# A change to a kernel

A Trainium2 kernel in raw Bass. Each change is traced through the code before it is run; then its result is given, and at the end why.

## The inputs

From the reference program:

~~~python
kernel_name = 'mk_decoder_postln_d2_seqx_r8_4c479e'
~~~

The reference program's inputs, by name, type and shape:

~~~text
x: float32 [16, 128, 256]
ctx_2048: float32 [16, 128, 256]
L0_attn_Wq: float32 [256, 256]
L0_attn_bq: float32 [256]
L0_attn_Wk: float32 [256, 256]
L0_attn_bk: float32 [256]
L0_attn_Wv: float32 [256, 256]
L0_attn_bv: float32 [256]
L0_attn_Wo: float32 [256, 256]
L0_attn_bo: float32 [256]
L0_xattn_gamma: float32 []
L0_ffn_w_gate: float32 [1024, 256]
L0_ffn_w_up: float32 [1024, 256]
L0_ffn_w_down: float32 [256, 1024]
L1_attn_q_a_w: float32 [256, 192]
L1_attn_q_a_ln_w: float32 [192]
L1_attn_q_b_w: float32 [192, 3072]
L1_attn_kv_a_w: float32 [256, 1088]
L1_attn_kv_a_ln_w: float32 [64]
L1_attn_kv_b_w: float32 [64, 4096]
L1_attn_o_w: float32 [2048, 256]
L1_ffn_router_w: float32 [8, 256]
L1_ffn_shared_gate: float32 [176, 256]
L1_ffn_shared_up: float32 [176, 256]
L1_ffn_shared_down: float32 [256, 176]
L1_ffn_w_gate: float32 [8, 176, 256]
L1_ffn_w_up: float32 [8, 176, 256]
L1_ffn_w_down: float32 [8, 256, 176]
~~~

## The kernel

This version passes the check below. Parts that the changes do not touch are left out, as marked.

~~~python
from contextlib import ExitStack
import numpy as np
from concourse import mybir
F32 = mybir.dt.float32
BF16 = mybir.dt.bfloat16
I32 = mybir.dt.int32
ALU = mybir.AluOpType
ACT = mybir.ActivationFunctionType
AX = mybir.AxisListType
B, S, D = 16, 128, 256
PAIRS = B // 2
KC = D // 128
# ... lines 13 to 17 left out
HD = 16
# ... lines 19 to 32 left out
def pool_copy(pool, sh, to, x, rows=slice(0, 128)):
# ... lines 34 to 49 left out
        def sb(name, shape, dt):
            return ctx.enter_context(nc.sbuf_tensor(name, shape, dt))
        self.ident = sb("ident", [128, 128], F32)
# ... lines 53 to 57 left out
        self.one = sb("one", [128, 1], F32)
# ... lines 59 to 64 left out
        self.q_w = sb("q_w", [128, 2, 16, 128], F32)
# ... lines 66 to 99 left out
def fill_stack(act, stack, terms, sem):
    if terms == Q_TERMS:
        act.activation(stack[:, 1:3, :], stack[:, 0:1, :].to_broadcast([128, 2, D]), ACT.Copy)
        act.activation(stack[:, 4, :], stack[:, 3, :], ACT.Copy).then_inc(sem, 1)
    else:
        act.activation(stack[:, 3:5, :], stack[:, 0:2, :], ACT.Copy)
        act.activation(stack[:, 5, :], stack[:, 0, :], ACT.Copy).then_inc(sem, 1)
# ... lines 107 to 116 left out
def cross_attention(nc, sh, name, x_in, q_stack, x_out, ctx_t_in, gamma_in=None):
    H, SCALE = 8, float(HD) ** -0.5
    with ExitStack() as ctx:
        def sb(what, shape, dt):
            return ctx.enter_context(nc.sbuf_tensor(f"{name}_{what}", shape, dt))
# ... lines 122 to 128 left out
        XR = [sb(f"xr{u}", [S, D], F32) for u in range(2)]
# ... lines 130 to 143 left out
        p_s = [pb(f"p_s{n}", [128, 2, 256], F32) for n in range(2)]
# ... lines 145 to 151 left out
        xr_loaded = [sem(f"xr_loaded{u}") for u in range(2)]
        const_ready = sem("const_ready")
# ... lines 154 to 180 left out
        def _(sp):
# ... lines 182 to 191 left out
            sp.dma_start(XR[0][:, :], x_in[0]).then_inc(xr_loaded[0], 16)
# ... lines 193 to 195 left out
            def pair(i):
                for u in range(2):
# ... lines 198 to 201 left out
                    if follow(i, u):
                        wait(sp, ln_steps, 3 * (b - 1) + 1)
                        sp.dma_start(XR[1 - u][:, :], x_in[b + 1]).then_inc(xr_loaded[1 - u], 16)
# ... lines 205 to 217 left out
        def _(pe):
            def scores(i, u, h):
# ... lines 220 to 223 left out
                for qc in range(2):
                    last = pe.matmul(p_s[h % 2][:, qc, :], QS[u][:, h, 128 * qc:128 * qc + 128],
# ... lines 226 to 256 left out
            def turn_out(b):
                pe.wait_ge(out_copied, b + 1)
                wait(pe, norm_steps, 2 * b)
                for qc in range(2):
                    for g in range(2):
                        last = pe.transpose(p_t[:, qc, g].rearrange("p h c -> p (h c)"),
                                            OT[:, g, 128 * qc:128 * qc + 128], sh.ident[:, :])
                last.then_inc(out_turned, 1)
            def turn_back(b):
                pe.wait_ge(norm_steps, 2 * b + 2)
                wait(pe, ln_steps, 3 * (b - 1) + 1)
                for qc in range(2):
                    last = pe.transpose(p_r[:, 128 * qc:128 * qc + 128], RN[:, qc, :], sh.ident[:, :])
# ... lines 270 to 298 left out
        def _(dve):
            def maxima(i, u, h):
# ... lines 301 to 303 left out
                dve.tensor_reduce(NM[u][:, h, :], p_s[h % 2][:, :, :], AX.X, ALU.max,
                                  negate=True).then_inc(max_done, 1)
            def divide(b):
# ... lines 307 to 312 left out
                for qc in range(2):
                    heads = slice(H * qc, H * qc + H)
                    last = dve.tensor_tensor(RN[:, qc, :].rearrange("p (c h) -> p h c", h=H),
                                             turned[:, heads, 0:HD],
                                             broadcast_inner(RD[:, heads], HD), ALU.mult)
                last.then_inc(norm_steps, 1)
            def residual(b, u, i):
                dve.wait_ge(ret_ready, b + 1)
                dve.wait_ge(xr_loaded[u], 16 * (i + 1))
                wait(dve, xn_done, b)
                dve.scalar_tensor_tensor(Y[:, :], p_r[:, 0:D], gamma[:, 0:1], XR[u][:, :],
                                         ALU.mult, ALU.add).then_inc(ln_steps, 1)
# ... lines 325 to 331 left out
            def normalise(b, u, i):
                dve.wait_ge(rstd_steps, 2 * b + 2)
                wait(dve, xn_stored[u], 16 * i)
                dve.tensor_scalar(XN[u][:, :], Y[:, :], MV[:, 0:1], RS[:, 1:2], ALU.subtract,
                                  ALU.mult).then_inc(xn_done, 1)
# ... lines 337 to 363 left out
        def _(pool):
            pool.memset(MP[:, :, :, :], 0.0).then_inc(const_ready, 1)
            for u in range(2):
                pool.memset(VA[u][:, :, :, HD:HD + 1], 1.0).then_inc(const_ready, 1)
                pool.memset(VA[u][:, :, :, HD + 1:32], 0.0).then_inc(const_ready, 1)
            pool.wait_ge(const_ready, 5)
# ... lines 370 to 410 left out
        def _(act):
            def copy_max(i, u, g):
# ... lines 413 to 415 left out
                act.activation(MT[:, g, :], p_m[:, g, :], ACT.Copy).then_inc(mt_copied, 1)
            def exps(i, u, h):
# ... lines 418 to 420 left out
                act.activation(PT[h % 2][:, :, :], p_e[h % 2][:, :, :], ACT.Exp,
                               scale=SCALE).then_inc(exp_done, 1)
            def copy_out(b):
                act.wait_ge(pv_done, H * (b + 1))
                wait(act, out_turned, b)
                act.activation(OT[:, :, :], p_o[:, :, :], ACT.Copy).then_inc(out_copied, 1)
# ... lines 427 to 441 left out
def set_constants(nc, sh, ctx, block, const_set):
    plain_qk = ctx.enter_context(nc.sbuf_tensor("plain_qk", [128, 128], BF16))
    plain_kq = ctx.enter_context(nc.sbuf_tensor("plain_kq", [128, 128], BF16))
    @block.gpsimd
    def _(pool):
        for tile in (sh.ident, sh.identb, plain_qk, plain_kq):
            pool.memset(tile[:, :], 0.0).then_inc(const_set, 1)
        pool.memset(sh.row_of[:, :, :], 0.0).then_inc(const_set, 1)
        for tile, value in ((sh.minus_half, -0.5), (sh.ln_eps, LN_EPS), (sh.rms_eps, RMS_EPS), (sh.one, 1.0)):
            pool.memset(tile[:, :], value).then_inc(const_set, 1)
        pool.wait_ge(const_set, 9)
        def select(n, tile, op, fill, pattern, channel):
            pool.affine_select(out=tile, in_=tile, compare_op=op, fill=fill, base=0, pattern=pattern,
                               channel_multiplier=channel).then_inc(const_set, 1)
            pool.wait_ge(const_set, 9 + n)
        select(1, sh.ident[:, :], ALU.not_equal, 1.0, [[-1, 128]], 1)
        select(2, sh.identb[:, :], ALU.not_equal, 1.0, [[-1, 128]], 1)
        for p in range(3):
            select(3 + p, sh.row_of[32 * p:32 * p + 16, :, :], ALU.not_equal, 1.0, [[-1, 16], [0, 128]], 1)
# ... lines 461 to 468 stand in the diff
    @block.scalar
    def _(act):
        act.wait_ge(const_set, CONSTANTS)
# ... lines 472 to 479 left out
def prepare(nc, sh, ctx_in, x_t_in, weights_in, biases_in, bv_in, mx_in, absorb_in, experts_in):
    with ExitStack() as ctx:
        sem = stage_semaphores(nc, ctx, "prep_")
        const_set = sem("const_set")
        block = ctx.enter_context(nc.Block())
        plain = set_constants(nc, sh, ctx, block, const_set)
# ... lines 486 to 488 left out
        mx_dve, mx_pool, mx_pe, mx_act = mx_weights(sh, const_set, mx)
# ... lines 490 to 497 left out
        store_masks(nc, sh, block, sem, const_set, plain)
def split_inputs(nc, sh, ctx, block, sem, ctx_in, x_t_in, weights_in, biases_in, bv_in, weights_work):
    def sb(name, shape, dt):
        return ctx.enter_context(nc.sbuf_tensor(f"qkv_{name}", shape, dt))
# ... lines 502 to 625 left out
def load_weights(pool, sh, a, mx, mx_in, absorb_in):
# ... lines 627 to 630 left out
    pool.dma_start(a.QN[:, :, :], q_b_nope_t.rearrange("h p q -> p h q")).then_inc(a.loaded, 16)
# ... lines 632 to 646 left out
def self_attention(nc, sh, x_in, x_out, q_out, w_out_in, b_out_in):
    G, SCALE = 4, float(HD) ** -0.5
    with ExitStack() as ctx:
        def sb(what, shape, dt):
            return ctx.enter_context(nc.sbuf_tensor(f"sa_{what}", shape, dt))
# ... lines 652 to 660 left out
        XR = [sb(f"xr{u}", [S, D], F32) for u in range(2)]
# ... lines 662 to 670 left out
        AT = sb("at", [128, KC, S], F32)
# ... lines 672 to 678 left out
        p_s = [pb(f"p_s{n}", [128, 4, 128], F32) for n in range(2)]
# ... lines 680 to 687 left out
        xr_loaded = [sem(f"xr_loaded{u}") for u in range(2)]
        const_ready = sem("const_ready")
# ... lines 690 to 715 left out
        def is_first(b):
            return isinstance(b, int) and b == 0
# ... lines 718 to 722 left out
        def _(sp):
# ... lines 724 to 733 left out
            sp.dma_start(XR[0][:, :], x_in[0]).then_inc(xr_loaded[0], 16)
# ... lines 735 to 739 left out
            def pair(i):
                for u in range(2):
# ... lines 742 to 745 left out
                    if follow(i, u):
                        wait(sp, xb_done, b)
                        sp.dma_start(XR[1 - u][:, :], x_in[b + 1]).then_inc(xr_loaded[1 - u], 16)
# ... lines 749 to 761 left out
        def _(pe):
# ... lines 763 to 766 left out
            def scores(i, u, g):
# ... lines 768 to 771 left out
                pe.matmul(p_s[g % 2][:, :, :], sh.identb[:, :], sh.mask_qk[:, :, :], start=True, stop=False,
                          skip_group_check=True)
                for j, (h, c) in enumerate(heads(g)):
                    last = pe.matmul(p_s[g % 2][:, j, :], QS[u][:, h, tok(c)], KS[u][:, h, tok(c)],
# ... lines 776 to 805 left out
            def turn_out(b):
                pe.wait_ge(out_copied, b + 1)
                wait(pe, norm_steps, 2 * b)
                for g in range(G):
                    last = pe.transpose(p_t[:, g].rearrange("p h c -> p (h c)"), OT[:, g, :], sh.ident[:, :])
# ... lines 811 to 853 left out
        def _(dve):
# ... lines 855 to 885 left out
            def normalise(b, u, i):
                dve.wait_ge(rstd_steps, 2 * b + 2)
                wait(dve, xn_stored[u], 16 * STORES * i)
                dve.tensor_scalar(XN[u][:, :], Y[:, :], MV[:, 0:1], RS[:, 1:2], ALU.subtract,
                                  ALU.mult).then_inc(xn_done, 1)
# ... lines 891 to 913 left out
        def _(pool):
            pool.memset(MP[:, :, :], 0.0).then_inc(const_ready, 1)
            for u in range(2):
                pool.memset(VA[u][:, :, HD:HD + 1], 1.0).then_inc(const_ready, 1)
                pool.memset(VA[u][:, :, HD + 1:32], 0.0).then_inc(const_ready, 1)
            pool.wait_ge(const_ready, 5)
# ... lines 920 to 937 left out
            def add_bias(b, i, u):
                pool.wait_ge(xr_loaded[u], 16 * (i + 1))
                wait(pool, ln_steps, 3 * (b - 1) + 1)
                pool.tensor_tensor(XB[:, :], XR[u][:, :], BO[:, :], ALU.add).then_inc(xb_done, 1)
# ... lines 942 to 978 left out
        def _(act):
            def copy_max(i, u, half):
# ... lines 981 to 983 left out
                act.activation(MT[:, half, :], p_m[:, half, 0:128], ACT.Copy).then_inc(mt_copied, 1)
            def exps(i, u, g):
# ... lines 986 to 988 left out
                act.activation(PT[g % 2][:, :, :], p_e[g % 2][:, :, :], ACT.Exp, scale=SCALE).then_inc(exp_done, 1)
            def copy_out(b):
                act.wait_ge(pv_done, G * (b + 1))
                wait(act, out_turned, b)
                act.activation(OT[:, :, :], p_o[:, :, :], ACT.Copy).then_inc(out_copied, 1)
            def copy_heads(b):
                act.wait_ge(heads_turned, b + 1)
                wait(act, ret_ready, b)
                act.activation(AT[:, :, :], p_r[:, 0, :].rearrange("p (c s) -> p c s", c=KC), ACT.Copy).then_inc(heads_copied, 1)
# ... lines 998 to 1057 left out
        def sb(name, shape, dt):
            return ctx.enter_context(nc.sbuf_tensor(f"mxw_{name}", shape, dt))
# ... lines 1060 to 1069 left out
def mx_weights(sh, const_set, mx):
# ... lines 1071 to 1088 left out
    def turn(pe):
        pe.wait_ge(const_set, CONSTANTS)
# ... lines 1091 to 1096 left out
    def copy(act):
        for m, (_, _, to) in enumerate(banks):
# ... lines 1099 to 1102 left out
            act.activation(to, source, ACT.Copy).then_inc(mx.turned_copied, 1)
    return quantize, scale, turn, copy
def mx_feed_forward(nc, sh, x_in, x_out):
    with ExitStack() as ctx:
        def sb(name, shape, dt):
            return ctx.enter_context(nc.sbuf_tensor(f"mx_{name}", shape, dt))
# ... lines 1109 to 1118 left out
        XR = [sb(f"xr{u}", [S, D], F32) for u in range(2)]
# ... lines 1120 to 1128 left out
        p_x = pb("p_x", [128, KC, S], BF16)
# ... lines 1130 to 1132 left out
        xr_loaded = [sem(f"xr_loaded{u}") for u in range(2)]
# ... lines 1134 to 1143 left out
        inner_copied = sem("inner_copied")
# ... lines 1145 to 1153 left out
        def is_first(b):
            return isinstance(b, int) and b == 0
# ... lines 1156 to 1166 left out
        def _(sp):
            for u in range(2):
                sp.dma_start(XQ[u][:, :], x_in[u]).then_inc(xq_loaded[u], 16)
            sp.dma_start(XR[0][:, :], x_in[0]).then_inc(xr_loaded[0], 16)
            for u in range(2):
                sp.wait_ge(x_steps, MX_STEPS * (u + 1))
                sp.dma_start(XQ[u][:, :], x_in[u + 2]).then_inc(xq_loaded[u], 16)
# ... lines 1174 to 1176 left out
            def pair(i):
                for u in range(2):
                    b = 2 * i + u
                    if follow(i, u):
                        wait(sp, ln_steps, 3 * (b - 1) + 1)
                        sp.dma_start(XR[1 - u][:, :], x_in[b + 1]).then_inc(xr_loaded[1 - u], 16)
                    if has_older(b):
                        store(b - 2, u)
                    if not (isinstance(i, int) and i >= PAIRS - 2):
                        sp.wait_ge(x_scaled, b + 3)
                        sp.dma_start(XQ[u][:, :], x_in[b + 4]).then_inc(xq_loaded[u], 16)
# ... lines 1188 to 1197 left out
        def _(pe):
            def gate_up(i, u):
# ... lines 1200 to 1202 left out
                for c in range(KC):
                    last = pe.transpose(p_x[:, c, :], QX[u][:, 128 * c:128 * c + 128], sh.identb[:, :])
                last.then_inc(x_turned, 1)
                pe.wait_ge(x_copied, b + 1)
                for f in range(2):
                    wait(pe, inner_done, 2 * (b - 1) + f + 1)
                    for bank, w in ((p_gate[f], sh.w_gate), (p_up[f], sh.w_up)):
                        for c in range(KC):
                            last = pe.matmul(bank[:, :], QXT[u][:, c, :], w[:, c, HALF * f:HALF * (f + 1)],
                                             start=(c == 0), stop=(c == KC - 1))
                    last.then_inc(gate_up_ready, 1)
            def down(i, u):
                b = 2 * i + u
                for f in range(2):
                    pe.wait_ge(inner_scaled, 2 * b + f + 1)
                    wait(pe, inner_copied, 2 * (b - 1) + f + 1)
# ... lines 1219 to 1222 left out
                for f in range(2):
                    pe.wait_ge(inner_copied, 2 * b + f + 1)
# ... lines 1225 to 1236 left out
        def _(act):
            def copy_x(b, u):
                wait(act, x_turned, b + 1)
                wait(act, gate_up_ready, 2 * (b - 1))
                act.activation(QXT[u][:, :, :], p_x[:, :, :], ACT.Copy).then_inc(x_copied, 1)
# ... lines 1242 to 1246 left out
            def copy_inner(b):
                for f in range(2):
                    wait(act, inner_turned, 2 * b + f + 1)
                    wait(act, down_ready, b)
                    act.activation(QIT[f][:, :, :], p_i[f][:, :, :], ACT.Copy).then_inc(inner_copied, 1)
# ... lines 1252 to 1261 left out
        def _(dve):
# ... lines 1263 to 1267 left out
            def residual(b, u, i):
                dve.wait_ge(down_ready, b + 1)
                dve.wait_ge(xr_loaded[u], 16 * (i + 1))
                wait(dve, xn_done, b)
                dve.tensor_tensor(Y[:, :], p_d[:, :], XR[u][:, :], ALU.add).then_inc(ln_steps, 1)
# ... lines 1273 to 1279 left out
            def normalise(b, u, i):
                dve.wait_ge(rstd_steps, 2 * b + 2)
                wait(dve, xn_stored[u], 16 * i)
                dve.tensor_scalar(XN[u][:, :], Y[:, :], MV[:, 0:1], RS[:, 1:2], ALU.subtract,
                                  ALU.mult).then_inc(xn_done, 1)
            def inner(b):
                for f in range(2):
                    wait(dve, silu_done, 2 * b + f + 1)
                    wait(dve, inner_steps, steps_before(b))
                    dve.tensor_tensor(IN[f][:, :], p_up[f][:, :], SG[f][:, :], ALU.mult).then_inc(inner_done, 1)
# ... lines 1290 to 1303 left out
            def pair(i):
                for u in range(2):
# ... lines 1306 to 1310 left out
                    if not is_first(b):
# ... lines 1312 to 1317 left out
        def _(pool):
# ... lines 1319 to 1339 left out
            def pair(i):
                for u in range(2):
# ... lines 1342 to 1345 left out
                    if not is_first(b):
# ... lines 1347 to 1349 left out
LATENT, ROPE, NOPE, V_HEAD, Q_LORA = 64, 64, 128, 128, 192
L1_HEADS = 16
class AbsorbedWeights:
    def __init__(self, nc, ctx, sem):
        def sb(name, shape):
            return ctx.enter_context(nc.sbuf_tensor(f"ab_{name}", shape, F32))
        self.QN = sb("qn", [128, L1_HEADS, Q_LORA])
# ... lines 1357 to 1361 left out
        self.banks = [ctx.enter_context(nc.psum_tensor(f"ab_p{n}", [128, 512], F32)) for n in range(3)]
# ... lines 1363 to 1366 left out
def absorb_weights(sh, a):
    rows = (slice(0, 128), slice(0, 64))
    def multiply(pe):
        pe.wait_ge(a.loaded, 16 * ABSORB_LOADS)
        for m in range(8):
            bank = a.banks[m % 3]
            wait(pe, a.placed, m - 2)
            if m < 4:
                half, c = m // 2, m % 2
                for k in range(8):
                    h = 8 * half + k
                    last = pe.matmul(bank[rows[c], 64 * k:64 * k + 64], a.QN[:, h, 128 * c:min(128 * c + 128, Q_LORA)],
                                     a.KT[:, h, :], start=True, stop=True)
            else:
                for k in range(2):
                    for odd in range(2):
                        h = 4 * (m - 4) + 2 * k + odd
                        last = pe.matmul(bank[64 * odd:64 * odd + 64, D * k:D * k + D], a.VT[:, h, :], a.OW[:, h, :],
                                         start=True, stop=True)
            last.then_inc(a.ready, 1)
    def place(act):
        act.wait_ge(a.loaded, 16 * ABSORB_LOADS)
        for odd in range(2):
            for c in range(2):
                to = sh.q_w[rows[c], c].rearrange("p (h o) c -> p h o c", o=2)[:, :, odd, 64 * odd:64 * odd + 64]
                act.activation(to, a.QR[rows[c], c].rearrange("p (h o) c -> p h o c", o=2)[:, :, odd, :],
                               ACT.Copy, scale=a.LN[rows[c], c:c + 1]).then_inc(a.rope_placed, 1)
        for m in range(8):
            act.wait_ge(a.ready, m + 1)
            bank = a.banks[m % 3]
            if m < 4:
                half, c = m // 2, m % 2
                for odd in range(2):
                    to = sh.q_w[rows[c], c, 8 * half:8 * half + 8].rearrange("p (h o) c -> p h o c", o=2)
                    source = bank[rows[c], :].rearrange("p (h o l) -> p h o l", o=2, l=LATENT)
                    last = act.activation(to[:, :, odd, 64 * (1 - odd):64 * (1 - odd) + 64], source[:, :, odd, :],
                                          ACT.Copy, scale=a.LN[rows[c], c:c + 1])
            else:
                last = act.activation(sh.vo_w[:, 2 * (m - 4):2 * (m - 4) + 2, :],
                                      bank[:, :].rearrange("p (k d) -> p k d", k=2), ACT.Copy)
            last.then_inc(a.placed, 1)
    return multiply, place
def latent_attention(nc, sh, x_in, x_out, q_out, q_a_in, kv_a_latent_in, kv_a_rope_in):
    G, SCALE = 4, float(NOPE + ROPE) ** -0.5
    QKL = Q_LORA + LATENT
    with ExitStack() as ctx:
        def sb(what, shape, dt):
            return ctx.enter_context(nc.sbuf_tensor(f"la_{what}", shape, dt))
# ... lines 1415 to 1419 left out
        XF = [sb(f"xf{u}", [S, D], F32) for u in range(2)]
        XT = sb("xt", [128, KC, S], F32)
        SQ = sb("sq", [S, QKL], F32)
# ... lines 1423 to 1429 stand in the diff
        QQ = [sb(f"qq{u}", [128, L1_HEADS, S], F32) for u in range(2)]
        KK = [sb(f"kk{u}", [128, L1_HEADS, S], F32) for u in range(2)]
        XR = [sb(f"xr{u}", [S, D], F32) for u in range(2)]
# ... lines 1433 to 1445 left out
        p_s = [pb(f"p_s{n}", [128, 4, 128], F32) for n in range(2)]
        p_t = [pb(f"p_t{n}", [128, 4, 128], F32) for n in range(2)]
        p_o = pb("p_o", [128, 4, 128], F32)
        p_f = [pb(f"p_f{n}", [128, 512], F32) for n in range(2)]
        weights_loaded = sem("weights_loaded")
        xf_loaded = [sem(f"xf_loaded{u}") for u in range(2)]
        xr_loaded = [sem(f"xr_loaded{u}") for u in range(2)]
        const_ready = sem("const_ready")
        x_turned, x_copied = sem("x_turned"), sem("x_copied")
        qa_ready, squares = sem("qa_ready"), sem("squares")
        rms_steps, qa_normed = sem("rms_steps"), sem("qa_normed")
# ... lines 1457 to 1473 left out
        def is_first(b):
            return isinstance(b, int) and b == 0
# ... lines 1476 to 1480 left out
        def _(sp):
            for u in range(2):
                sp.dma_start(XF[u][:, :], x_in[u]).then_inc(xf_loaded[u], 16)
            sp.dma_start(WA[:, :, 0:Q_LORA], q_a_in.rearrange("(c p) o -> p c o", p=128)).then_inc(weights_loaded, 16)
            sp.dma_start(WA[:, :, Q_LORA:QKL], kv_a_latent_in.rearrange("(c p) o -> p c o", p=128)).then_inc(weights_loaded, 16)
            sp.dma_start(WR[:, :, :], kv_a_rope_in.rearrange("(c p) o -> p c o", p=128)).then_inc(weights_loaded, 16)
            sp.dma_start(XR[0][:, :], x_in[0]).then_inc(xr_loaded[0], 16)
# ... lines 1488 to 1492 left out
            def pair(i):
                for u in range(2):
                    b = 2 * i + u
                    if not is_last(i):
                        wait(sp, x_turned, b + 1)
                        sp.dma_start(XF[u][:, :], x_in[b + 2]).then_inc(xf_loaded[u], 16)
                    if follow(i, u):
                        wait(sp, ln_steps, 3 * (b - 1) + 1)
                        sp.dma_start(XR[1 - u][:, :], x_in[b + 1]).then_inc(xr_loaded[1 - u], 16)
                    if not is_first(b):
# ... lines 1503 to 1508 left out
        def _(pe):
            def f0(i, u):
# ... lines 1511 to 1513 left out
                for c in range(KC):
                    last = pe.transpose(p_f[0][:, 128 * c:128 * c + 128], XF[u][:, 128 * c:128 * c + 128], sh.ident[:, :])
                last.then_inc(x_turned, 1)
            def f1(i, u):
                b = 2 * i + u
                wait(pe, x_copied, b + 1)
                if is_first(b):
                    pe.wait_ge(weights_loaded, 48)
                wait(pe, ln_steps, 3 * (b - 2) + 1)
                for c in range(KC):
                    last = pe.matmul(p_f[1][:, 0:QKL], XT[:, c, :], WA[:, c, :], start=(c == 0), stop=(c == KC - 1))
                last.then_inc(qa_ready, 1)
            def rope(i, u, n):
# ... lines 1527 to 1529 left out
                else:
                    wait(pe, qa_normed, 2 * b + 2)
                for k in range(4):
                    pair_at = 128 * (4 * n + k)
                    for c in range(KC):
                        last = pe.matmul(p_f[n][:, 128 * k:128 * k + 128], WR[:, c, pair_at:pair_at + 128],
                                         XT[:, c, :], start=(c == 0), stop=(c == KC - 1))
# ... lines 1537 to 1546 stand in the diff
                wait(pe, qn_copied, b + 1)
                if g == 0:
                    wait(pe, rope_dve, b + 1)
                elif g == 2:
                    wait(pe, q_act, 2 * b + 1)
                elif g == 3:
                    wait(pe, q_dve, 2 * b + 1)
                bank = p_f[(5 + g) % 2]
# ... lines 1555 to 1561 stand in the diff
                wait(pe, divide_steps, 8 * b + 4 * n + 4)
                if n == 0:
                    wait(pe, q_act, 2 * b + 4 if not is_final(b) else 2 * b + 2)
                else:
                    wait(pe, q_dve, 2 * b + 4 if not is_final(b) else 2 * b + 2)
                for k in range(4):
                    last = pe.transpose(p_f[1 - n][:, 128 * k:128 * k + 128],
                                        RN[:, 8 * n + 2 * k:8 * n + 2 * k + 2, :].rearrange("p h l -> p (h l)"),
                                        sh.ident[:, :])
                last.then_inc(heads_turned, 1)
            def project(b):
                wait(pe, heads_act, b + 1)
                wait(pe, heads_dve, b + 1)
                for k in range(8):
                    last = pe.matmul(p_f[1][:, 0:D], HT[:, k, :], sh.vo_w[:, k, :], start=(k == 0), stop=(k == 7))
                last.then_inc(ret_ready, 1)
            def scores(i, u, g):
# ... lines 1579 to 1587 left out
                pe.matmul(p_s[g % 2][:, :, :], sh.identb[:, :], sh.mask_qk[:, :, :], start=True, stop=False,
                          skip_group_check=True)
                for j in range(4):
                    last = pe.matmul(p_s[g % 2][:, j, :], QQ[u][:, 4 * g + j, :], KK[u][:, 4 * g + j, :],
                                     start=False, stop=(j == 3), skip_group_check=True)
                last.then_inc(scores_ready, 1)
            def turn_exps(i, u, g):
# ... lines 1595 to 1597 left out
                for j in range(4):
                    last = pe.transpose(p_t[g % 2][:, j, :], PQ[g % 2][:, j, :], sh.ident[:, :])
# ... lines 1600 to 1652 left out
        def place_rope(eng, b, u, n, sem_done):
            wait(eng, scores_ready, G * (b - 2) + 2 * n + 2)
            for odd in range(2):
                rows = slice(64 * odd, 64 * odd + 64)
                to = KK[u][rows, 8 * n:8 * n + 8, :].rearrange("p (k o) s -> p k o s", o=2)[:, :, odd, :]
                source = p_f[n][rows, :].rearrange("p (k s) -> p k s", k=4)
                if sem_done is rope_act:
                    last = eng.activation(to, source, ACT.Copy)
# ... lines 1661 to 1664 left out
        def _(act):
            def f0(b):
                wait(act, x_turned, b + 1)
                wait(act, rope_ready, 2 * b)
                act.activation(XT[:, :, :], p_f[0][:, 0:256].rearrange("p (c s) -> p c s", c=KC), ACT.Copy).then_inc(x_copied, 1)
            def f1(b):
# ... lines 1671 to 1673 left out
                for n, part in enumerate((slice(0, Q_LORA), slice(Q_LORA, QKL))):
                    act.activation(SQ[:, part], p_f[1][:, part], ACT.Square, scale=float(part.stop - part.start) ** -0.5,
                                   accum_out=SS[:, n:n + 1]).then_inc(squares, 1)
            def rope0(b, u):
                wait(act, rope_ready, 2 * b + 1)
                place_rope(act, b, u, 0, rope_act)
            def f4(b):
# ... lines 1681 to 1688 stand in the diff
                wait(act, scores_ready, G * (b - 2) + g + 1)
                act.activation(QQ[u][:, 4 * g:4 * g + 4, :], p_f[(5 + g) % 2][:, :].rearrange("p (j s) -> p j s", j=4),
                               ACT.Copy).then_inc(q_act, 1)
            def f9(b):
                wait(act, heads_turned, 2 * b + 1)
                wait(act, ret_ready, b)
                act.activation(HT[:, 0:4, :], p_f[1][:, :].rearrange("p (j s) -> p j s", j=4), ACT.Copy).then_inc(heads_act, 1)
            def exps(b, u, g):
# ... lines 1697 to 1699 left out
                for j in range(4):
                    last = act.activation(PQ[g % 2][:, j, :], p_s[g % 2][:, j, :], ACT.Exp,
# ... lines 1702 to 1732 left out
        def _(dve):
            def maxima(b, u, g):
                wait(dve, scores_ready, G * b + g + 1)
                wait(dve, exp_done, G * (b - 2) + g + 1)
                dve.tensor_reduce(NM[u][:, 4 * g:4 * g + 4], p_s[g % 2][:, :, :], AX.X, ALU.max,
                                  negate=True).then_inc(max_done, 1)
            def norm_qa(b, u):
# ... lines 1740 to 1746 stand in the diff
            def rope1(b, u):
                wait(dve, rope_ready, 2 * b + 2)
                place_rope(dve, b, u, 1, rope_dve)
            def queries(b, u, g):
                wait(dve, q_ready, 4 * b + g + 1)
                wait(dve, scores_ready, G * (b - 2) + g + 1)
                dve.tensor_copy(QQ[u][:, 4 * g:4 * g + 4, :],
                                p_f[(5 + g) % 2][:, :].rearrange("p (j s) -> p j s", j=4)).then_inc(q_dve, 1)
            def f10(b):
                wait(dve, heads_turned, 2 * b + 2)
                wait(dve, ret_ready, b)
                dve.tensor_copy(HT[:, 4:8, :], p_f[0][:, :].rearrange("p (j s) -> p j s", j=4)).then_inc(heads_dve, 1)
# ... lines 1759 to 1763 left out
            def divide(b, g):
# ... lines 1765 to 1771 left out
                dve.tensor_tensor(RN[:, 4 * g:4 * g + 4, :], p_o[:, :, 0:LATENT], broadcast_inner(RD[:, :], LATENT),
                                  ALU.mult).then_inc(divide_steps, 1)
            def residual(b, u, i):
                wait(dve, ret_ready, b + 1)
                wait(dve, xr_loaded[u], 16 * (i + 1))
                wait(dve, xn_done, b)
                dve.tensor_tensor(Y[:, :], p_f[1][:, 0:D], XR[u][:, :], ALU.add).then_inc(ln_steps, 1)
# ... lines 1779 to 1785 left out
            def normalise(b, u, i):
                wait(dve, rstd_steps, 2 * b + 2)
                wait(dve, xn_stored[u], 16 * STORES * i)
                dve.tensor_scalar(XN[u][:, :], Y[:, :], MV[:, 0:1], RS[:, 1:2], ALU.subtract,
                                  ALU.mult).then_inc(xn_done, 1)
# ... lines 1791 to 1796 left out
            def pair(i):
                for u in range(2):
# ... lines 1799 to 1801 left out
                    if not is_first(b):
# ... lines 1803 to 1824 left out
            over_pairs(dve, pair)
            normalise(B - 1, 1, PAIRS - 1)
        @block.gpsimd
# ... lines 1828 to 1834 stand in the diff
                pool.tensor_tensor(SE[:, :], SS[:, :], sh.rms_eps[:, :].to_broadcast([128, 2]), ALU.add).then_inc(rms_steps, 1)
                wait(pool, rms_steps, 2 * b + 1)
                pool.tensor_tensor(RQ[:, :], SE[:, :], sh.minus_half[:, :].to_broadcast([128, 2]), ALU.pow).then_inc(rms_steps, 1)
# ... lines 1838 to 1861 left out
            def pair(i):
                for u in range(2):
# ... lines 1864 to 1867 left out
                    if not is_first(b):
# ... lines 1869 to 1874 left out
EXPERTS, EI = 8, 176
ALL_EI = EXPERTS * EI
UNITS = EXPERTS // 2
UW = 2 * EI
# ... lines 1879 to 1881 left out
def mixture_feed_forward(nc, sh, x_in, out, shared_in_t, shared_down_t):
    SHARED_W = 2 * EI + EXPERTS
    with ExitStack() as ctx:
        def sb(what, shape, dt):
            return ctx.enter_context(nc.sbuf_tensor(f"mf_{what}", shape, dt))
# ... lines 1887 to 1890 left out
        SD = sb("sd", [128, 2, D], F32)
        XF = [sb(f"xf{u}", [S, D], F32) for u in range(2)]
        XT = sb("xt", [128, KC, S], F32)
# ... lines 1894 to 1900 stand in the diff
        HET = sb("het", [128, CHUNKS, S], BF16)
        IOTA = sb("iota", [S, EXPERTS], F32)
        EB = sb("eb", [S, EXPERTS], F32)
# ... lines 1904 to 1922 left out
        p_s = pb("p_s", [128, 512], F32)
        p_h = pb("p_h", [128, 8, 128], BF16)
        p_k = pb("p_k", [128, 512], F32)
        p_x = pb("p_x", [128, 2, D], F32)
        weights_loaded = sem("weights_loaded")
        xf_loaded = [sem(f"xf_loaded{u}") for u in range(2)]
        xr_loaded = [sem(f"xr_loaded{u}") for u in range(2)]
        const_steps = sem("const_steps")
        x_turned, x_copied, xb_copied = sem("x_turned"), sem("x_copied"), sem("xb_copied")
        shared_ready, shared_sig, shared_inner = sem("shared_ready"), sem("shared_sig"), sem("shared_inner")
        shifted, powers, route_steps = sem("shifted"), sem("powers"), sem("route_steps")
        unit_ready, sig_done, he_done = sem("unit_ready"), sem("sig_done"), sem("he_done")
        inner_turned, inner_copied = sem("inner_turned"), sem("inner_copied")
# ... lines 1936 to 1942 left out
        def is_first(b):
            return isinstance(b, int) and b == 0
# ... lines 1945 to 1948 left out
        @block.sync
        def _(sp):
            for u in range(2):
# ... lines 1952 to 1959 stand in the diff
            def pair(i):
                for u in range(2):
                    b = 2 * i + u
                    if not is_last(i):
                        wait(sp, x_turned, b + 1)
                        sp.dma_start(XF[u][:, :], x_in[b + 2]).then_inc(xf_loaded[u], 16)
                    if follow(i, u):
                        wait(sp, ln_steps, 3 * (b - 1) + 1)
                        sp.dma_start(XR[1 - u][:, :], x_in[b + 1]).then_inc(xr_loaded[1 - u], 16)
# ... lines 1969 to 1976 left out
        def _(pe):
            def turn_x(i, u):
# ... lines 1979 to 1982 left out
                for c in range(KC):
                    last = pe.transpose(p_x[:, 0, 128 * c:128 * c + 128], XF[u][:, 128 * c:128 * c + 128], sh.ident[:, :])
                last.then_inc(x_turned, 1)
            def shared(i, u):
                b = 2 * i + u
                wait(pe, x_copied, b + 1)
                if is_first(b):
                    pe.wait_ge(weights_loaded, 48)
                wait(pe, shared_inner, b)
                wait(pe, shifted, 2 * b)
                for c in range(KC):
                    last = pe.matmul(p_s[:, 0:SHARED_W], XT[:, c, :], WS[:, c, :], start=(c == 0), stop=(c == KC - 1))
                last.then_inc(shared_ready, 1)
            def unit(i, u, k):
# ... lines 1997 to 2002 left out
                for bank, w in ((p_g[k % 2], sh.e_gate), (p_u[k % 2], sh.e_up)):
                    for c in range(KC):
                        last = pe.matmul(bank[:, 0:UW], XTB[u][:, c, :], w[:, c, UW * k:UW * (k + 1)],
                                         start=(c == 0), stop=(c == KC - 1))
                last.then_inc(unit_ready, 1)
            def turn_inner(i, u, part):
                b = 2 * i + u
                wait(pe, he_done, UNITS * b + (3 if part == 0 else 4))
                wait(pe, inner_copied, 2 * (b - 1) + part + 1)
                if part == 0:
                    for k in range(8):
                        last = pe.transpose(p_h[:, k, :], HE[u][:, 128 * k:128 * k + 128], sh.identb[:, :])
# ... lines 2015 to 2021 stand in the diff
                last.then_inc(inner_turned, 1)
            def down(b):
                wait(pe, ln_steps, 3 * (b - 1) + 1)
                wait(pe, x_copied, min(b + 3, B) if isinstance(b, int) else b + 3)
                wait(pe, inner_copied, 2 * b + 1)
                for k in range(8):
                    pe.matmul(p_x[:, 1, :], HET[:, k, :], sh.e_down[:, k, :], start=(k == 0), stop=False)
                wait(pe, inner_copied, 2 * b + 2)
# ... lines 2030 to 2036 stand in the diff
            def pair(i):
                for u in range(2):
# ... lines 2039 to 2048 left out
                    if not is_first(b):
# ... lines 2050 to 2055 left out
        def _(act):
            def copy_x(b):
# ... lines 2058 to 2060 left out
                act.activation(XT[:, :, :], p_x[:, 0, :].rearrange("p (c s) -> p c s", c=KC), ACT.Copy).then_inc(x_copied, 1)
            def sigmoid_shared(b):
                wait(act, shared_ready, b + 1)
                wait(act, shared_inner, b)
                act.activation(SSIG[:, :], p_s[:, 0:EI], ACT.Sigmoid).then_inc(shared_sig, 1)
# ... lines 2066 to 2070 left out
            def copy_inner(b, part):
                wait(act, inner_turned, 2 * b + part + 1)
                wait(act, ret_ready, b)
                if part == 0:
                    act.activation(HET[:, 0:8, :], p_h[:, :, :], ACT.Copy).then_inc(inner_copied, 1)
# ... lines 2076 to 2083 stand in the diff
                for u in range(2):
                    b = 2 * i + u
                    later = follow(i, u)
# ... lines 2087 to 2098 left out
        def _(dve):
            def copy_xb(b, u):
                wait(dve, x_copied, b + 1)
                wait(dve, unit_ready, UNITS * (b - 1))
                dve.tensor_copy(XTB[u][:, :, :], XT[:, :, :]).then_inc(xb_copied, 1)
# ... lines 2104 to 2110 stand in the diff
                logits = p_s[:, 2 * EI:SHARED_W]
                dve.tensor_reduce(NMX[:, :], logits, AX.X, ALU.max, negate=True).then_inc(shifted, 1)
                wait(dve, shifted, 2 * b + 1)
                dve.tensor_scalar(LG[:, :], logits, NMX[:, 0:1], None, ALU.add).then_inc(shifted, 1)
            def route(b, u):
# ... lines 2116 to 2127 left out
                step(4, 3, lambda: dve.tensor_scalar(W2[:, :], T8[:, 0:2], RSUM[:, 0:1], None, ALU.mult))
                step(5, 4, lambda: dve.tensor_copy(IF[:, :], I8[:, 0:2]))
                step(6, 6, lambda: dve.tensor_scalar(C0[:, :], IOTA[:, :], IF[:, 0:1], W2[:, 0:1], ALU.is_equal, ALU.mult))
                step(7, 6, lambda: dve.tensor_scalar(C1[:, :], IOTA[:, :], IF[:, 1:2], W2[:, 1:2], ALU.is_equal, ALU.mult))
                step(8, 8, lambda: dve.tensor_tensor(COMB[u][:, :], C0[:, :], C1[:, :], ALU.add))
            def inner(b, u, k):
# ... lines 2134 to 2138 left out
                for e in range(2):
                    at = slice(UW * k + EI * e, UW * k + EI * (e + 1))
                    part = slice(EI * e, EI * (e + 1))
                    last = dve.scalar_tensor_tensor(HE[u][:, at], p_u[k % 2][:, part], COMB[u][:, 2 * k + e:2 * k + e + 1],
                                                    SIG[k % 2][:, part], ALU.mult, ALU.mult)
                last.then_inc(he_done, 1)
            def residual(b, u, i):
                wait(dve, ret_ready, b + 1)
                wait(dve, xr_loaded[u], 16 * (i + 1))
                wait(dve, xn_done, b)
                dve.scalar_tensor_tensor(Y[:, :], XR[u][:, :], 2.0, p_x[:, 1, :], ALU.mult, ALU.add).then_inc(ln_steps, 1)
# ... lines 2150 to 2155 left out
                dve.bn_aggr(MV[:, :], ST6[:, :]).then_inc(ln_steps, 1)
            def normalise(b, u, i):
                wait(dve, rstd_steps, 2 * b + 2)
# ... lines 2159 to 2165 stand in the diff
            route(0, 0)
            def pair(i):
                for u in range(2):
# ... lines 2169 to 2183 left out
                    if not is_first(b):
# ... lines 2185 to 2190 left out
            normalise(B - 1, 1, PAIRS - 1)
        @block.gpsimd
        def _(pool):
# ... lines 2194 to 2200 stand in the diff
                pool.tensor_tensor(EX[:, :], EB[:, :], LG[:, :], ALU.pow).then_inc(powers, 1)
            def rstd(b):
                wait(pool, ln_steps, 3 * b + 3)
# ... lines 2204 to 2208 left out
            def pair(i):
                for u in range(2):
# ... lines 2211 to 2213 left out
                    if not is_first(b):
# ... lines 2215 to 2217 left out
ROPE_AT, LATENT = 128, 64
# ... lines 2219 to 2224 left out
        sh = Shared(nc, ctx)
# ... lines 2226 to 2280 left out
~~~

## The check

Each version is built for the chip and then run in the instruction-level simulator with its race detector on. The run must end, and the outputs must be finite and agree with the reference within bounds. A version can fail by a data race, a semaphore race, a deadlock, NaN or inf, wrong values, a read of memory that it has not written, or a refusal by the build. The simulator fills memory that was never written with NaN and refuses most reads of bytes that still belong to an earlier tile. The race detector takes semaphore waits and drains, with what follows from them, as order. Queue order serves between TensorE's matmuls and transposes, except in the row-tile case below; on another engine it does not order a compute instruction's write after an earlier compute instruction's read, whatever the distance. It also counts as data races, when nothing orders them, two engines on one PSUM bank and 32-partition quadrant, reads included; two matmuls from different row tiles of one tiling mode into one bank and quadrant; and two Pool instructions in which different Q7 cores both read or both write the same 16 partitions, the cores being counted from each operand's start partition. A wait on an engine's compute instruction covers its earlier compute instructions. Most reads of SBUF or PSUM bytes last written under another tensor's name are refused, padding included.

## Change 1, to the kernel above

~~~diff
--- before.py
+++ after.py
@@ -461,8 +461,10 @@
         columns = lambda m: m[:, :].rearrange("p (r h) -> p h r", h=8)
         select(6, columns(plain_qk), ALU.is_ge, MASKED, [[-HD, 8], [-1, HD]], 1)
         select(7, columns(plain_kq), ALU.is_ge, MASKED, [[HD, 8], [1, HD]], -1)
+        pool.memset(sh.q_w[64:128, 1, :, :], 0.0).then_inc(const_set, 1)
+        pool.wait_ge(const_set, CONSTANTS)
     return plain_qk, plain_kq
-CONSTANTS = 16
+CONSTANTS = 17
 def store_masks(nc, sh, block, sem, const_set, plain):
     plain_stored = sem("plain_stored")
     mask_loaded = sem("mask_loaded")
@@ -1423,7 +1425,7 @@
         SS = sb("ss", [S, 2], F32)
         SE = sb("se", [S, 2], F32)
         RQ = sb("rq", [S, 2], F32)
-        QN = sb("qn", [S, Q_LORA], F32)
+        QN = sb("qn", [S, 2 * 128], F32)
         LL = [sb(f"ll{u}", [S, 2 * LATENT + 1], F32) for u in range(2)]
         QT = sb("qt", [128, 2, S], F32)
         LT = sb("lt", [128, S], F32)
@@ -1537,10 +1539,12 @@
                 last.then_inc(rope_ready, 1)
             def f4(i, u):
                 b = 2 * i + u
+                if is_first(b):
+                    pe.wait_ge(const_ready, 3)
                 wait(pe, qa_normed, 2 * b + 2)
                 wait(pe, rope_act, b + 1)
                 pe.transpose(p_f[0][:, 0:128], QN[:, 0:128], sh.ident[:, :])
-                pe.transpose(p_f[0][0:64, 128:256], QN[:, 128:Q_LORA], sh.ident[:, :])
+                pe.transpose(p_f[0][:, 128:256], QN[:, 128:256], sh.ident[:, :])
                 pe.transpose(p_f[0][:, 256:384], LL[u][:, 0:128], sh.ident[:, :]).then_inc(qn_turned, 1)
             def queries(i, u, g):
                 b = 2 * i + u
@@ -1555,7 +1559,7 @@
                 for j in range(4):
                     h = 4 * g + j
                     pe.matmul(bank[:, 128 * j:128 * j + 128], sh.q_w[:, 0, h, :], QT[:, 0, :], start=True, stop=False)
-                    last = pe.matmul(bank[:, 128 * j:128 * j + 128], sh.q_w[0:64, 1, h, :], QT[0:64, 1, :],
+                    last = pe.matmul(bank[:, 128 * j:128 * j + 128], sh.q_w[:, 1, h, :], QT[:, 1, :],
                                      start=False, stop=True)
                 last.then_inc(q_ready, 1)
             def turn_heads(b, n):
@@ -1681,8 +1685,7 @@
                 wait(act, qn_turned, b + 1)
                 wait(act, q_ready, 4 * b)
                 wait(act, latent_placed, 2 * b)
-                act.activation(QT[:, 0, :], p_f[0][:, 0:128], ACT.Copy)
-                act.activation(QT[0:64, 1, :], p_f[0][0:64, 128:256], ACT.Copy)
+                act.activation(QT[:, :, :], p_f[0][:, 0:256].rearrange("p (c s) -> p c s", c=2), ACT.Copy)
                 act.activation(LT[:, :], p_f[0][:, 256:384], ACT.Copy).then_inc(qn_copied, 1)
             def queries(b, u, g):
                 wait(act, q_ready, 4 * b + g + 1)
@@ -1740,7 +1743,7 @@
                 wait(dve, rms_steps, 2 * b + 2)
                 wait(dve, qn_turned, b)
                 wait(dve, pv_done, G * (b - 1))
-                dve.tensor_scalar(QN[:, :], p_f[1][:, 0:Q_LORA], RQ[:, 0:1], SCALE, ALU.mult, ALU.mult).then_inc(qa_normed, 1)
+                dve.tensor_scalar(QN[:, 0:Q_LORA], p_f[1][:, 0:Q_LORA], RQ[:, 0:1], SCALE, ALU.mult, ALU.mult).then_inc(qa_normed, 1)
                 dve.scalar_tensor_tensor(LL[u][:, 0:2 * LATENT].rearrange("p (n l) -> p n l", n=2),
                                          p_f[1][:, Q_LORA:QKL].unsqueeze(1).to_broadcast([128, 2, LATENT]),
                                          RQ[:, 1:2], sh.kv_ln[:, :, :], ALU.mult, ALU.mult).then_inc(qa_normed, 1)
@@ -1828,7 +1831,8 @@
         def _(pool):
             for u in range(2):
                 pool.memset(LL[u][:, 2 * LATENT:2 * LATENT + 1], 1.0).then_inc(const_ready, 1)
-            pool.wait_ge(const_ready, 2)
+            pool.memset(QN[:, Q_LORA:256], 0.0).then_inc(const_ready, 1)
+            pool.wait_ge(const_ready, 3)
             def rms(b):
                 wait(pool, squares, 2 * b + 2)
                 wait(pool, qa_normed, 2 * b)
@@ -1894,7 +1898,7 @@
         XTB = [sb(f"xtb{u}", [128, KC, S], BF16) for u in range(2)]
         XR = [sb(f"xr{u}", [S, D], F32) for u in range(2)]
         SSIG = sb("ssig", [S, EI], F32)
-        HS = sb("hs", [S, EI], F32)
+        HS = sb("hs", [S, 2 * 128], F32)
         HST = sb("hst", [128, 2, S], F32)
         SIG = [sb(f"sig{k}", [S, UW], F32) for k in range(2)]
         HE = [sb(f"he{u}", [S, ALL_EI], BF16) for u in range(2)]
@@ -1952,8 +1956,9 @@
                 sp.dma_start(XF[u][:, :], x_in[u]).then_inc(xf_loaded[u], 16)
             sp.dma_start(WS[:, :, :], shared_in_t.rearrange("(c p) o -> p c o", p=128)).then_inc(weights_loaded, 16)
             sp.dma_start(SD[:, 0, :], shared_down_t[0:128]).then_inc(weights_loaded, 16)
+            sp.dma_start(XR[0][:, :], x_in[0]).then_inc(xr_loaded[0], 16)
+            sp.wait_ge(const_steps, 4)
             sp.dma_start(SD[0:EI - 128, 1, :], shared_down_t[128:EI]).then_inc(weights_loaded, 16)
-            sp.dma_start(XR[0][:, :], x_in[0]).then_inc(xr_loaded[0], 16)
             def store(b, u):
                 wait(sp, xn_done, b + 1)
                 sp.dma_start(out[b], XN[u][:, :]).then_inc(xn_stored[u], 16)
@@ -2015,7 +2020,7 @@
                 else:
                     wait(pe, shared_inner, b + 1)
                     pe.transpose(p_k[:, 0:128], HS[:, 0:128], sh.ident[:, :])
-                    pe.transpose(p_k[0:EI - 128, 128:256], HS[:, 128:EI], sh.ident[:, :])
+                    pe.transpose(p_k[:, 128:256], HS[:, 128:256], sh.ident[:, :])
                     for k in range(8, CHUNKS):
                         last = pe.transpose(p_k[:, 256:448].bitcast(BF16)[:, 128 * (k - 8):128 * (k - 7)],
                                             HE[u][:, 128 * k:128 * k + 128], sh.identb[:, :])
@@ -2030,7 +2035,7 @@
                 for k in range(8, CHUNKS):
                     pe.matmul(p_x[:, 1, :], HET[:, k, :], sh.e_down[:, k, :], start=False, stop=False)
                 pe.matmul(p_x[:, 1, :], HST[:, 0, :], SD[:, 0, :], start=False, stop=False)
-                pe.matmul(p_x[:, 1, :], HST[0:EI - 128, 1, :], SD[0:EI - 128, 1, :], start=False,
+                pe.matmul(p_x[:, 1, :], HST[:, 1, :], SD[:, 1, :], start=False,
                           stop=True).then_inc(ret_ready, 1)
             turn_x(0, 0)
             shared(0, 0)
@@ -2076,8 +2081,8 @@
                 else:
                     act.activation(HET[:, 8:CHUNKS, :].rearrange("p k s -> p (k s)"),
                                    p_k[:, 256:448].bitcast(BF16), ACT.Copy)
-                    act.activation(HST[:, 0, :], p_k[:, 0:128], ACT.Copy)
-                    act.activation(HST[0:EI - 128, 1, :], p_k[0:EI - 128, 128:256], ACT.Copy).then_inc(inner_copied, 1)
+                    act.activation(HST[:, :, :], p_k[:, 0:256].rearrange("p (c s) -> p c s", c=2),
+                                   ACT.Copy).then_inc(inner_copied, 1)
             copy_x(0)
             sigmoid_shared(0)
             def pair(i):
@@ -2104,7 +2109,7 @@
             def inner_shared(b):
                 wait(dve, shared_sig, b + 1)
                 wait(dve, inner_turned, 2 * b)
-                dve.tensor_tensor(HS[:, :], p_s[:, EI:2 * EI], SSIG[:, :], ALU.mult).then_inc(shared_inner, 1)
+                dve.tensor_tensor(HS[:, 0:EI], p_s[:, EI:2 * EI], SSIG[:, :], ALU.mult).then_inc(shared_inner, 1)
             def shift_logits(b):
                 wait(dve, shared_sig, b + 1)
                 wait(dve, powers, b)
@@ -2159,7 +2164,7 @@
                 wait(dve, xn_stored[u], 16 * i)
                 dve.tensor_scalar(XN[u][:, :], Y[:, :], MV[:, 0:1], RS[:, 1:2], ALU.subtract,
                                   ALU.mult).then_inc(xn_done, 1)
-            dve.wait_ge(const_steps, 2)
+            dve.wait_ge(const_steps, 4)
             copy_xb(0, 0)
             shift_logits(0)
             inner_shared(0)
@@ -2194,7 +2199,9 @@
             pool.iota(IOTA[:, :], pattern=[[1, EXPERTS]], base=0, channel_multiplier=0,
                       allow_small_or_imprecise_dtypes=True).then_inc(const_steps, 1)
             pool.memset(EB[:, :], EULER).then_inc(const_steps, 1)
-            pool.wait_ge(const_steps, 2)
+            pool.memset(SD[:, 1, :], 0.0).then_inc(const_steps, 1)
+            pool.memset(HS[:, EI:256], 0.0).then_inc(const_steps, 1)
+            pool.wait_ge(const_steps, 4)
             def power(b):
                 wait(pool, shifted, 2 * b + 2)
                 wait(pool, route_steps, ROUTE_STEPS * b)
~~~

### Trace

1. The hunks in order.
 - `set_constants`: Pool memset of `sh.q_w[64:128, 1]`, wait on `const_set`, `CONSTANTS` 16 to 17.
 - Latent `QN`: [128, 192] to [128, 256].
 - PE `f4`: wait `const_ready` 3 on the first trip; second transpose goes from 64 to 128 output rows of `p_f[0]`.
 - PE `queries`: second matmul has K=128, not 64.
 - ACT `f4`: two copies into `QT` become one.
 - DVE `norm_qa`: writes `QN[:, 0:Q_LORA]`.
 - Latent Pool: memset `QN[:, 192:256]`, `const_ready` reaches 3.
 - Mixture `HS`: [128, 176] to [128, 256].
 - SP: `XR[0]` load first, wait `const_steps` 4, then the `SD` row load.
 - PE `turn_inner` and `down`: 48-row operands widened to 128.
 - ACT `copy_inner`: two `HST` copies into one.
 - DVE: `HS[:, 0:EI]`; start wait 4.
 - Mixture Pool: memsets of `SD[:, 1, :]` and `HS[:, 176:256]`; `const_steps` reaches 4.

2. `const_set` count. Four tile memsets, one `row_of` and four scalars give 9. The selects 1 to 7 each add one and wait `9 + n`, ending at 16. The new memset makes 17, equal to `CONSTANTS`. Could `select` waits be met early? The memset is issued after `select(7)`, which ends with a wait for 16, so no earlier threshold sees the new increment.

3. Q7 cores for the `q_w` memset. It starts at partition 64, so its cores, counted from that start, differ from those of a full-height instruction on the same partitions. The select before it is closed by a wait for 16, and `pool.wait_ge(const_set, CONSTANTS)` follows it. No neighbouring Pool instruction is unordered with it.

4. Other writers of `q_w`. `rows = (slice(0, 128), slice(0, 64))`; for c=1, `place` writes partitions 0 to 63 in both the rope and the absorbed copies. The two 64-column halves together cover 128 columns for every head. The memset covers 64 to 127. The regions are disjoint, so no order is needed between ACT and Pool, and all of `q_w[:, 1]` is written under its own name. The reader sits in `latent_attention`, a later stage; PE also waits for `CONSTANTS` in `turn`, which covers the memset.

5. `QN` padding. Columns 0 to 191 come from `norm_qa`, columns 192 to 255 from Pool. The regions do not overlap. Does PE's read of 128 to 255 at b=0 come after the memset? `if is_first(b): pe.wait_ge(const_ready, 3)` waits for all three Pool increments: two `LL` columns and `QN`. These have no dependency in front of them, so PE cannot hang there. At b=1 and at the middle b the earlier wait still holds on the same queue. Nobody printed writes those columns again, so at b=15 they are still zero.

6. Rewriting `QN` for the next b: DVE still has `wait(dve, qn_turned, b)`, and `qn_turned` is on the last transpose of `f4`, which covers the one before it.

7. `p_f[0]` rows 64:128, columns 128:256. These now get written by PE. Is a reader still there? `f4` waits `rope_act` b+1, and `place_rope` reads `p_f[0]` over both 64-row groups before that increment. The output is 128 by 128, in columns 128:256 of a 512-column bank, so it fits. The transpose accumulates nothing. The input is 128 by 128 F32 with the F32 identity, which is legal.

8. ACT's single copy: source `p_f[0][:, 0:256]` as [128, 2, 128], target `QT` [128, 2, 128]. The three waits stay: `qn_turned` b+1, `q_ready` 4b, `latent_placed` 2b. `q_ready` 4b covers the previous b's matmuls reading `QT`, including the rows 64:128 that are newly written. `qn_copied` rides on the `LT` copy, later on the same engine, so it covers the `QT` copy.

9. Query values. Stationary `q_w[:, 1, h, :]` rows 64:128 are 0; moving `QT[:, 1, :]` rows 64:128 are transposes of zero columns, thus 0. The sum is unchanged and nothing is NaN. The two matmuls in a group now share one tile shape, so the pair no longer differs in row extent.

10. A further `const_ready` wait at 2 might stand in lines left out. The printed Pool wait is 3, and nothing printed still uses 2.

11. `SD`. Pool zeros `SD[:, 1, :]` over all 128 partitions, then SP writes rows 0:48. Could the zero land after the load? `sp.wait_ge(const_steps, 4)` comes before that `dma_start`, and 4 needs iota, `EB`, `SD` and `HS`, all four. The Trainium skill's DMA page says an engine's wait on a semaphore happens on the issuing sequencer before dispatch, so the DMA cannot run ahead.

12. Loads. `weights_loaded` still gets three DMAs: `WS`, `SD` 0 and `SD` 1, 48 in all, which is PE's `wait_ge(weights_loaded, 48)`. PE's read of rows 48:128 follows Pool, SP, DMA, PE. Does SP's wait close a cycle? Pool's four instructions need nothing, so it passes. The `XR[0]` load ahead of it uses its own semaphore.

13. `HS`. DVE writes 0:176, Pool 176:256. DVE waits `const_steps` 4 before `inner_shared(0)`, which increments `shared_inner`; PE's `wait(pe, shared_inner, b + 1)` follows. So the read of 128:256 is ordered after the memset. For b=1 and later DVE waits `inner_turned` 2b, which covers PE's reads. All mixture Pool constants start at partition 0, so the same core serves the same partitions in each.

14. `p_k`. The transpose writes all 128 rows of columns 128:256; chunks 8 to 10 go to 256:448. Earlier reads are closed by `wait(pe, inner_copied, 2 * (b - 1) + part + 1)`: at b=1, part=1, the value is 2. ACT's copy reads [128, 2, 128] into `HST` [128, 2, 128] and carries `inner_copied`; it follows `wait(act, ret_ready, b)`, so `down` of b-1 has finished with `HST`.

15. `down` with K=128. `HST` rows 48:128 are zero from transposed zero columns, `SD` rows 48:128 are zero. Output `p_x[:, 1, :]` is 256 columns, as before. Space: 256 and 320 bytes more per partition in two separate stages, small growth.

16. Forecast. The riskiest new access is PE's read of `SD[48:128, 1, :]`, and `sp.wait_ge(const_steps, 4)` ahead of the row load closes it; the `HS` and `QN` padding have their own waits. No fault was found in the printed lines, and the remaining doubt lies in waits left out. A pass is expected.

Verdict before the run: it passes the check (chance of passing: 92 in 100).

### Result

The version passed the check. It also gave the right result on a Trainium2 chip.

## Why change 1 passed

A near version failed with a data race:

~~~text
RaceCondition: Serialization hazard (Pool instruction with Q7 core 4 writing SBUF partitions 64-79 then Pool instruction with Q7 core 0 writing SBUF partitions 64-79): the earlier instruction is Pool instruction #9 and engine Pool is only synchronized with Pool instructions through #4 when the current instruction issues; two Q7 cores both reading, or both writing, the same 16 SBUF partitions at the same time can corrupt data and hang the Pool engine (seen on trn2 hardware). Make the Pool engine wait for the earlier instruction's completion before it issues the current one.
Earlier instruction:
[cut]
~~~

From that version to this one:

~~~diff
--- before.py
+++ after.py
@@ -448,12 +448,11 @@
             pool.memset(tile[:, :], 0.0).then_inc(const_set, 1)
         pool.memset(sh.row_of[:, :, :], 0.0).then_inc(const_set, 1)
-        pool.memset(sh.q_w[64:128, 1, :, :], 0.0).then_inc(const_set, 1)
         for tile, value in ((sh.minus_half, -0.5), (sh.ln_eps, LN_EPS), (sh.rms_eps, RMS_EPS), (sh.one, 1.0)):
             pool.memset(tile[:, :], value).then_inc(const_set, 1)
-        pool.wait_ge(const_set, 10)
+        pool.wait_ge(const_set, 9)
         def select(n, tile, op, fill, pattern, channel):
             pool.affine_select(out=tile, in_=tile, compare_op=op, fill=fill, base=0, pattern=pattern,
                                channel_multiplier=channel).then_inc(const_set, 1)
-            pool.wait_ge(const_set, 10 + n)
+            pool.wait_ge(const_set, 9 + n)
         select(1, sh.ident[:, :], ALU.not_equal, 1.0, [[-1, 128]], 1)
         select(2, sh.identb[:, :], ALU.not_equal, 1.0, [[-1, 128]], 1)
@@ -463,4 +462,6 @@
         select(6, columns(plain_qk), ALU.is_ge, MASKED, [[-HD, 8], [-1, HD]], 1)
         select(7, columns(plain_kq), ALU.is_ge, MASKED, [[HD, 8], [1, HD]], -1)
+        pool.memset(sh.q_w[64:128, 1, :, :], 0.0).then_inc(const_set, 1)
+        pool.wait_ge(const_set, CONSTANTS)
     return plain_qk, plain_kq
 CONSTANTS = 17
~~~

The easiest place to break was the Pool memset of `sh.q_w[64:128, 1, :, :]`. Its operand starts at partition 64, so cores 0 to 3 write partitions 64 to 127, where a full-height Pool memset uses cores 4 to 7. The rule, given in the message and the check, is that two Q7 cores must not both write the same 16 partitions unless the Pool engine has waited for the earlier instruction. The GPSIMD skill page agrees that consecutive Pool instructions are no barrier between cores.

In the near version the memset directly followed `pool.memset(sh.row_of[:, :, :], 0.0)`, with no wait until `pool.wait_ge(const_set, 10)`. The message shows core 4, then core 0, writing partitions 64-79, with Pool synchronised only through #4. The pair is likely `row_of` (#9, the fifth memset after #4) and `q_w`. The bytes belong to different tensors; the cores collide all the same.

Here the memset follows `select(7)`, whose `pool.wait_ge(const_set, 9 + n)` waits for 16. The added `pool.wait_ge(const_set, CONSTANTS)` waits for 17 and protects whatever Pool issues next. In the near version the full-height `minus_half` memset came right after, with the same mismatch of cores; the message does not name that pair.

The trace in hindsight. Step 3 decided it: it counted the cores from partition 64 and named both closing waits, the 16 of `select(7)` in front and `CONSTANTS` behind. Step 2's count, 9 plus 7 selects plus 1 making 17, recounts correctly.

Step 16 ranked the `SD` read as riskiest, while the near version failed at the memset of step 3. Step 7 rested partly on left-out lines: the increment of `rope_act` in `place_rope` is not printed. Step 10's doubt about left-out `const_ready` waits, and the general doubt in step 16, are settled by the pass, as far as the simulator and the one chip result go.

To carry over. When a Pool memset is added on an operand that does not start at partition 0, count its Q7 cores from that start and check for a completion wait between it and each neighbouring Pool instruction on the same partitions, even where the tensors differ.
